# A change to a kernel

A Trainium2 kernel in Tile for eight cores. Each change is traced through the code before it is run; then its result is given, and at the end why.

## The inputs

From the reference program:

~~~python
kernel_name = 'mk_flamingo_gated_d1_seqx_r4_21e41c'
~~~

The reference program's inputs, by name, type and shape, before any split over the cores:

~~~text
x: bfloat16 [8, 256, 512]
ctx_2048: bfloat16 [8, 256, 512]
g_xattn: bfloat16 [1]
g_ffn: bfloat16 [1]
L0_ffn_norm_w: bfloat16 [512]
L0_ffn_gate_w: bfloat16 [16, 512]
L0_ffn_gate_b: bfloat16 [16]
L0_ffn_w1: bfloat16 [16, 1024, 512]
L0_ffn_b1: bfloat16 [16, 1024]
L0_ffn_w2: bfloat16 [16, 512, 512]
L0_ffn_b2: bfloat16 [16, 512]
~~~

## The kernel

This version passes the check below.

~~~python
from contextlib import nullcontext
from concourse import bass, mybir
from concourse.libnrt import PhysicalAddress, get_dma_mask_from_physical, logical_to_physical_core_id
BF = mybir.dt.bfloat16
F32 = mybir.dt.float32
I32 = mybir.dt.int32
U32 = mybir.dt.uint32
ALU = mybir.AluOpType
ACT = mybir.ActivationFunctionType
AX = mybir.AxisListType
GROUP = [list(range(8))]
SILU_CAP = 11.914 / (1.0 + 2.718281828459045 ** -11.914)
def input_shard_spec():
    e8 = ("core_a", "core_b", "hbm")
    return {
        "x": (e8, None, None),
        "ctx_2048": (e8, None, None),
        "L0_ffn_w1": (e8, None, None),
        "L0_ffn_b1": (e8, None),
        "L0_ffn_w2": (e8, None, None),
    }
def kernel(tc, ins, outs):
    nc = tc.nc
    x, ctx = ins["x"], ins["ctx_2048"]
    w1, w2, b1, b2 = ins["L0_ffn_w1"], ins["L0_ffn_w2"], ins["L0_ffn_b1"], ins["L0_ffn_b2"]
    out = outs[0]
    NT = 1024
    DUMP = 512
    t_all = nc.dram_tensor("t_all", [2 * NT, 512], BF)
    dacc = [nc.dram_tensor(f"dacc{b}", [NT + DUMP, 512], BF) for b in range(2)]
    PE = mybir.EngineType.PE
    SYNC = mybir.DependencyInfo(mybir.DependencyClass.Sync, mybir.DependencyReason.DATA)
    NOSYNC = mybir.DependencyInfo(mybir.DependencyClass.NoSync, mybir.DependencyReason.DATA)
    with (
        tc.sbuf_pool(name="const", bufs=1) as cp,
        tc.sbuf_pool(name="work", bufs=2) as wp,
        tc.sbuf_pool(name="wstage", bufs=1) as wsp,
        tc.sbuf_pool(name="moe", bufs=2) as mp,
        tc.psum_pool(name="psmm", bufs=1) as pmm,
    ):
        x_sb = cp.tile([128, 2, 512], BF, name="x_sb")
        c_sb = cp.tile([128, 2, 512], BF, name="c_sb")
        for b in range(2):
            nc.sync.dma_start(out=x_sb[:, b], in_=x[0].rearrange("(p b) f -> p b f", b=2)[:, b])
        nc.scalar.dma_start(out=c_sb[:], in_=ctx[0].rearrange("(p b) f -> p b f", b=2))
        gx = cp.tile([128, 2], BF, name="gx")
        nw4 = cp.tile([4, 128], BF, name="nw4")
        gw = cp.tile([16, 512], BF, name="gw")
        gb = cp.tile([1, 16], BF, name="gb")
        b1r = cp.tile([8, 256], BF, name="b1r")
        b2s = cp.tile([16, 512], BF, name="b2s")
        w1s = wsp.tile([128, 2, 4, 1024], BF, name="w1s")
        w2s = wsp.tile([128, 2, 4, 512], BF, name="w2s")
        nc.scalar.dma_start(out=gx[:, 0:1], in_=ins["g_xattn"][:].unsqueeze(0).to_broadcast([128, 1]))
        nc.scalar.dma_start(out=gx[:, 1:2], in_=ins["g_ffn"][:].unsqueeze(0).to_broadcast([128, 1]))
        nc.sync.dma_start(out=nw4[:], in_=ins["L0_ffn_norm_w"][:].rearrange("(k p) -> k p", p=128))
        nc.sync.dma_start(out=gw[:], in_=ins["L0_ffn_gate_w"][:, :])
        nc.sync.dma_start(out=gb[:], in_=ins["L0_ffn_gate_b"][:].unsqueeze(0))
        nc.sync.dma_start(out=b1r[:], in_=b1[:, :].rearrange("e (c q) -> (e c) q", q=256))
        def load_w1(e, c0, c1):
            return nc.sync.dma_start(out=w1s[:, e, c0:c1], in_=w1[e].rearrange("(c p t) h -> p c (t h)", p=128, t=2)[:, c0:c1])
        def load_w2(e):
            return nc.sync.dma_start(out=w2s[:, e], in_=w2[e].rearrange("(q p) i -> p q i", p=128))
        load_w1(0, 0, 4)
        load_w2(0)
        load_w1(1, 0, 4)
        nc.sync.dma_start(out=b2s[:], in_=b2[:, :])
        NB = 6
        banks = [pmm.tile([128, 512], F32, name=f"mm{i}") for i in range(8)]
        mms, trs = banks[:NB], banks[NB:]
        turn = [0, 0]
        warm = cp.tile([128, 512], BF, name="warm")
        nc.vector.memset(warm[:], 0.5)
        for i in range(8):
            nc.tensor.matmul(banks[i][:], lhsT=warm[:, 0:128], rhs=warm[:], start=True, stop=True)
        def keep_warm(n, data, behind=None, bank=None):
            bank = next_mm() if bank is None else mms[bank][:]
            for _ in range(n):
                i = nc.tensor.matmul(bank, lhsT=data[:, 0:128], rhs=data, start=True, stop=True)
                if behind is not None:
                    tc.add_manual_dep(i.ins, behind.ins.name, NOSYNC, reason="order")
        def next_mm():
            turn[0] += 1
            return mms[turn[0] % NB][:]
        def next_tr():
            turn[1] += 1
            return trs[turn[1] % 2][:]
        def next_bf():
            return next_mm().bitcast(BF)
        onesb = cp.tile([128, 128], BF, name="onesb")
        nc.vector.memset(onesb[:], 1.0)
        mhalf = cp.tile([128, 4], F32, name="mhalf")
        nc.vector.memset(mhalf[:], -0.5)
        ident = cp.tile([128, 128], BF, name="ident")
        tri = cp.tile([128, 128], BF, name="tri")
        nc.gpsimd.affine_select(out=ident[:], in_=onesb[:], pattern=[[-1, 128]], compare_op=ALU.is_equal, fill=0.0, base=0, channel_multiplier=1)
        MAGIC = 12582912.0
        tilef = cp.tile([128, 128], BF, name="tilef")
        nc.vector.memset(tilef[:], 1.0 / 128)
        trif = cp.tile([128, 128], BF, name="trif")
        nc.gpsimd.affine_select(out=trif[:], in_=tilef[:], pattern=[[1, 128]], compare_op=ALU.is_gt, fill=0.0, base=0, channel_multiplier=-1)
        tr_ = nc.vector.scalar_tensor_tensor(out=tri[:], in0=ident[:], scalar=64.5 / 128, in1=trif[:], op0=ALU.mult, op1=ALU.add)
        iotf = cp.tile([128, 128], F32, name="iotf")
        nc.gpsimd.iota(iotf[:], pattern=[[1, 128]], base=0, channel_multiplier=0, allow_small_or_imprecise_dtypes=True)
        iota = cp.tile([128, 128], BF, name="iota")
        io_ = nc.vector.tensor_scalar(out=iota[:], in0=iotf[:], scalar1=-1.0 / 128, scalar2=63.5 / 128, op0=ALU.mult, op1=ALU.add)
        hio = cp.tile([128, 8], F32, name="hio")
        nc.gpsimd.iota(hio[:], pattern=[[1, 8]], base=-4095, channel_multiplier=0, allow_small_or_imprecise_dtypes=True)
        hi_ = nc.vector.tensor_scalar(out=hio[:], in0=hio[:], scalar1=MAGIC, scalar2=None, op0=ALU.add)
        vals = cp.tile([128, 2, 2, 8, 3], BF, name="vals")
        for b in range(2):
            nc.gpsimd.iota(vals[:, b, :, :, 0], pattern=[[0, 2], [128, 8]], base=b * NT, channel_multiplier=0, allow_small_or_imprecise_dtypes=True)
            nc.gpsimd.iota(vals[:, b, :, :, 2], pattern=[[0, 2], [0, 8]], base=0, channel_multiplier=1, allow_small_or_imprecise_dtypes=True)
        dump = cp.tile([128, 2, 4], F32, name="dump")
        nc.gpsimd.iota(dump[:], pattern=[[0, 2], [128, 4]], base=NT, channel_multiplier=1, allow_small_or_imprecise_dtypes=True)
        thr = cp.tile([1, 4, 4], F32, name="thr")
        nc.gpsimd.iota(thr[:], pattern=[[0, 4], [128, 4]], base=0, channel_multiplier=0, allow_small_or_imprecise_dtypes=True)
        zero = cp.tile([128, 512], BF, name="zero")
        nc.gpsimd.memset(zero[:], 0.0)
        def order(inst, *befores):
            for o in befores:
                tc.add_manual_dep(inst.ins, o.ins.name, NOSYNC, reason="order")
            return inst
        def clear(b, row, rows, behind):
            zd = nc.sync.dma_start(out=dacc[b][row : row + rows, :].rearrange("(p a) f -> p a f", p=128), in_=zero[:].unsqueeze(1).to_broadcast([128, rows // 128, 512]))
            tc.add_manual_dep(zd.ins, behind.ins.name, SYNC, reason="clear later")
        junk = cp.tile([128, 16], BF, name="junk")
        nc.scalar.activation(out=junk[:], in_=onesb[:, 0:16], func=ACT.Tanh)
        th = cp.tile([128, 2], F32, name="th")
        nc.scalar.activation(out=th[:], in_=gx[:], func=ACT.Tanh)
        thh = cp.tile([128, 1], F32, name="thh")
        nc.scalar.activation(out=thh[:], in_=th[:, 0:1], func=ACT.Copy, scale=0.5)
        st = wp.tile([128, 2, 6], F32, name="stx")
        mvx = wp.tile([128, 2, 2], F32, name="mvx")
        rsx = wp.tile([128, 2], F32, name="rsx")
        vex = wp.tile([128, 2], F32, name="vex")
        q_sb = cp.tile([128, 2, 512], BF, name="q_sb")
        for b in range(2):
            order(nc.vector.bn_stats(out=st[:, b], in_=x_sb[:, b]), *(before if b else (hi_, io_, tr_)))
            nc.vector.bn_aggr(out=mvx[:, b], in_=st[:, b])
            before = (nc.vector.tensor_scalar(out=vex[:, b : b + 1], in0=mvx[:, b, 1:2], scalar1=1e-5, scalar2=None, op0=ALU.add),)
            pw_ = nc.gpsimd.tensor_tensor(out=rsx[:, b : b + 1], in0=vex[:, b : b + 1], in1=mhalf[:, 0:1], op=ALU.pow)
            nc.vector.tensor_scalar(out=q_sb[:, b], in0=x_sb[:, b], scalar1=mvx[:, b, 0:1], scalar2=rsx[:, b : b + 1], op0=ALU.subtract, op1=ALU.mult)
        vt = cp.tile([128, 4, 256], BF, name="vt")
        pvt = next_bf()
        for i in range(4):
            for b in range(2):
                nc.tensor.transpose(pvt[:, i * 256 + b * 128 : i * 256 + b * 128 + 128], c_sb[:, b, i * 128 : i * 128 + 128], ident[:])
        nc.scalar.activation(out=vt[:].rearrange("p a b -> p (a b)"), in_=pvt, func=ACT.Copy, scale=thh[:, 0:1])
        s_sb = cp.tile([128, 4, 512], BF, name="s_sb")
        pss = [next_mm() for i in range(4)]
        for b in range(2):
            for i in range(4):
                qk = nc.tensor.matmul(pss[i], lhsT=q_sb[:, b, i * 128 : i * 128 + 128], rhs=c_sb[:, b], start=b == 0, stop=b == 1)
        for i in range(4):
            tanh = nc.scalar.activation(out=s_sb[:, i], in_=pss[i], func=ACT.Tanh, scale=1.0 / 32.0)
        psmall = next_bf()
        nc.tensor.transpose(psmall[:, 0:4], nw4[:], ident[0:4, 0:4])
        for k in range(4):
            nc.tensor.transpose(psmall[:, 16 + k * 16 : 32 + k * 16], gw[:, k * 128 : k * 128 + 128], ident[0:16, 0:16])
        for tt in range(2):
            nc.tensor.transpose(psmall[:, 96 + tt * 8 : 104 + tt * 8], b1r[:].rearrange("q (p t) -> q t p", t=2)[:, tt], ident[0:8, 0:8])
        nw = cp.tile([128, 4], F32, name="nw")
        order(nc.scalar.activation(out=nw[:], in_=psmall[:, 0:4], func=ACT.Copy), tanh)
        gwt = cp.tile([128, 4, 16], BF, name="gwt")
        for k in range(4):
            nc.scalar.activation(out=gwt[:, k], in_=psmall[:, 16 + k * 16 : 32 + k * 16], func=ACT.Copy, scale=nw[:, k : k + 1])
        b1a = cp.tile([128, 8], F32, name="b1a")
        b1b = cp.tile([128, 8], F32, name="b1b")
        order(nc.scalar.activation(out=b1a[:], in_=psmall[:, 96:104], func=ACT.Copy, scale=1.702), tanh)
        order(nc.scalar.activation(out=b1b[:], in_=psmall[:, 104:112], func=ACT.Copy, bias=1.0), tanh)
        x1 = cp.tile([128, 2, 512], F32, name="x1")
        st1 = wp.tile([128, 2, 6], F32, name="st1")
        mv1 = wp.tile([128, 2, 2], F32, name="mv1")
        vv = wp.tile([128, 2, 2], F32, name="vv")
        rr = wp.tile([128, 2, 2], F32, name="rr")
        t_sb = cp.tile([128, 2, 512], BF, name="t_sb")
        svt = cp.tile([128, 2], F32, name="svt")
        mean1 = cp.tile([128, 2], F32, name="mean1")
        pos_ = []
        for b in range(2):
            po = next_mm()
            order(nc.tensor.matmul(po, lhsT=ident[:], rhs=x_sb[:, b], start=True, stop=False), qk)
            for i in range(4):
                pv = nc.tensor.matmul(po, lhsT=vt[:, i, b * 128 : b * 128 + 128], rhs=s_sb[:, i], start=False, stop=i == 3)
                if b == 1 and i > 0:
                    order(pv, pv0)
            pv0 = pv
            pos_.append(po)
        def normalize(b, stats_after=(), t_after=()):
            order(nc.vector.bn_stats(out=st1[:, b], in_=pos_[b]), *stats_after)
            nc.vector.bn_aggr(out=mv1[:, b], in_=st1[:, b])
            vi = nc.vector.tensor_scalar(out=vv[:, b, 0:1], in0=mv1[:, b, 1:2], scalar1=1.0 + 1e-5, scalar2=1e-10, op0=ALU.mult, op1=ALU.add)
            nc.gpsimd.tensor_tensor(out=rr[:, b, 0:1], in0=vv[:, b, 0:1], in1=mhalf[:, 0:1], op=ALU.pow)
            ti = order(nc.vector.tensor_scalar(out=t_sb[:, b], in0=pos_[b], scalar1=mv1[:, b, 0:1], scalar2=rr[:, b, 0:1], op0=ALU.subtract, op1=ALU.mult), *t_after)
            return vi, ti
        gall = [cp.tile([16, 128], BF, name=f"gall{b}") for b in range(2)]
        gt = [cp.tile([16, 128], BF, name=f"gt{b}") for b in range(2)]
        CW = 256
        delta = [[cp.tile([128, 8, CW], BF, name=f"delta{b}{w}") for w in range(2)] for b in range(2)]
        oall = [[cp.tile([128, 8, 512], BF, name="oall0")], [cp.tile([128, 8, CW], BF, name=f"oall1{w}") for w in range(2)]]
        base = cp.tile([128, 2, 512], F32, name="base")
        fin = cp.tile([128, 2, 512], BF, name="fin")
        with tc.collective(
            replica_groups=GROUP, sems=12,
            shared_outs=[t_all[0:NT, :], t_all[NT:, :], gall[0][:], gall[1][:], *[t[:] for g in (delta, oall) for h in g for t in h]],
        ) as cc:
            tt_sb = cp.tile([128, 2, 4, 128], BF, name="tt_sb")
            lg = cp.tile([128, 2, 24], F32, name="lg")
            NEG = -3.0e38
            nc.vector.memset(lg[:], NEG)
            g16 = cp.tile([128, 2, 16], BF, name="g16")
            gsum = wp.tile([128, 2], F32, name="gsum")
            grec = wp.tile([128, 2], F32, name="grec")
            v8 = wp.tile([128, 2, 8], F32, name="v8")
            nv = wp.tile([128, 2], F32, name="nv")
            rp = wp.tile([128, 2, 24], F32, name="rp")
            mk = wp.tile([128, 2, 16], F32, name="mk")
            ex = wp.tile([128, 2, 16], F32, name="ex")
            exm = wp.tile([128, 2, 16], F32, name="exm")
            gbank = {}
            def logits(b):
                gbank[b] = next_mm()
                bank = gbank[b]
                ptt = bank.bitcast(BF)[:, 0:512]
                for k in range(4):
                    nc.tensor.transpose(ptt[:, k * 128 : k * 128 + 128], t_sb[:, b, k * 128 : k * 128 + 128], ident[:])
                nc.vector.tensor_copy(out=tt_sb[:, b].rearrange("p a b -> p (a b)"), in_=ptt)
                plg = bank[:, 256:272]
                for k in range(4):
                    nc.tensor.matmul(plg, lhsT=tt_sb[:, b, k], rhs=gwt[:, k], start=k == 0, stop=False)
                pl = nc.tensor.matmul(plg, lhsT=onesb[0:1, :], rhs=gb[:], start=False, stop=True)
                return pl
            def gate_top(b, before=()):
                plg = gbank[b][:, 256:272]
                order(nc.vector.max(out=v8[:, b], in_=plg), *before)
                nc.vector.tensor_scalar(out=nv[:, b : b + 1], in0=v8[:, b, 0:1], scalar1=-1.0, scalar2=None, op0=ALU.mult)
                nc.vector.tensor_copy(out=lg[:, b, 0:16], in_=plg)
                nc.vector.memset(v8[:, b, 4:8], NEG)
                exi = nc.scalar.activation(out=ex[:, b], in_=plg, func=ACT.Exp, bias=nv[:, b : b + 1])
                nc.vector.match_replace(out=rp[:, b], in_to_replace=v8[:, b], in_values=lg[:, b], imm_value=NEG)
                return exi, nc.vector.tensor_tensor(out=mk[:, b], in0=lg[:, b, 0:16], in1=rp[:, b, 0:16], op=ALU.not_equal)
            def gate_norm(b, before=(), before_pe=(), before_copy=()):
                order(nc.vector.scalar_tensor_tensor(out=exm[:, b], in0=ex[:, b], scalar=1.0, in1=mk[:, b], op0=ALU.mult, op1=ALU.mult, accum_out=gsum[:, b : b + 1]), *before)
                nc.vector.reciprocal(out=grec[:, b : b + 1], in_=gsum[:, b : b + 1])
                nc.vector.tensor_scalar(out=g16[:, b], in0=exm[:, b], scalar1=grec[:, b : b + 1], scalar2=None, op0=ALU.mult)
                pgt = gbank[b].bitcast(BF)[0:16, 640:768]
                pt = order(nc.tensor.transpose(pgt, g16[:, b], ident[:]), *before_pe)
                return order(nc.vector.tensor_copy(out=gt[b][:], in_=pgt), *before_copy), pt
            def send_t(b):
                return cc.remote_dma_broadcast_einops(t_all[b * NT : b * NT + NT, :], t_sb[:, b], remote_sem=cc.sems[b], repeat="R p f -> S (R p) f")
            def send_g(b):
                return cc.remote_dma_broadcast_einops(gall[b][:], gt[b][:], remote_sem=cc.sems[2 + 9 * b], rearrange="R (S e) t -> S (R e) t")
            vi0, _ = normalize(0)
            incs = [send_t(0)]
            pl0 = logits(0)
            exi, _ = gate_top(0)
            gtc, pt0 = gate_norm(0)
            gincs = [send_g(0)]
            _, t1 = normalize(1, (vi0,), (gtc,))
            pl1 = logits(1)
            incs.append(send_t(1))
            tc.add_manual_dep(load_w2(1).ins, t1.ins.name, SYNC, reason="the tokens first")
            cc.wait_inc(cc.sems[2], gincs[0], acquire=[gall[0][:]])
            cc.wait_inc(cc.sems[0], incs[0], acquire=[t_all[0:NT, :]])
            psv = next_mm()
            for b in range(2):
                for i in range(4):
                    nc.tensor.matmul(psv[:, b : b + 1], lhsT=vt[:, i, b * 128 : b * 128 + 128], rhs=onesb[:, 0:1], start=i == 0, stop=i == 3)
            nc.scalar.activation(out=svt[:], in_=psv[:, 0:2], func=ACT.Copy)
            w1t = cp.tile([128, 2, 4, 2, 512], BF, name="w1t")
            w2t = cp.tile([128, 2, 4, 512], BF, name="w2t")
            def flip_w1(e, k, behind=None, want_pe=False):
                pw = next_tr().bitcast(BF)
                for tt in range(2):
                    for c in range(4):
                        f = nc.tensor.transpose(pw[:, tt * 512 + c * 128 : tt * 512 + c * 128 + 128], w1s[:, e, c, tt * 512 + k * 128 : tt * 512 + k * 128 + 128], ident[:])
                        if behind is not None:
                            tc.add_manual_dep(f.ins, behind.ins.name, NOSYNC, reason="later weights")
                dst = w1t[:, e, k].rearrange("p t i -> p (t i)")
                wi = nc.scalar.activation(out=dst, in_=pw, func=ACT.Copy, scale=nw[:, k : k + 1])
                return f if want_pe else wi
            def flip_w2(e, k2, behind=None, want_pe=False):
                pw = next_tr().bitcast(BF) if e == 0 else next_bf()
                for kk in range(2):
                    for q in range(4):
                        k = k2 * 2 + kk
                        f = nc.tensor.transpose(pw[:, kk * 512 + q * 128 : kk * 512 + q * 128 + 128], w2s[:, e, q, k * 128 : k * 128 + 128], ident[:])
                        if behind is not None:
                            tc.add_manual_dep(f.ins, behind.ins.name, NOSYNC, reason="later weights")
                dst = w2t[:, e, k2 * 2 : k2 * 2 + 2].rearrange("p k d -> p (k d)")
                if e == 1:
                    return nc.vector.tensor_scalar(out=dst, in0=pw, scalar1=1.0 / 1.702, scalar2=None, op0=ALU.mult)
                wi = nc.scalar.activation(out=dst, in_=pw, func=ACT.Copy, scale=1.0 / 1.702)
                return f if want_pe else wi
            for k in range(4):
                wi = flip_w1(0, k, pv if k < 2 else pl0)
                if k >= 2:
                    order(wi, exi)
            keep_warm(2, warm[:], pl0, 0)
            wi = order(flip_w2(0, 0, pt0), wi)
            keep_warm(2, warm[:], pt0, 0)
            for b in range(2):
                order(nc.scalar.activation(out=x1[:, b], in_=pos_[b], func=ACT.Identity, bias=svt[:, b : b + 1]), wi)
            m = cp.tile([128, 2, 8, 2], BF, name="m")
            hr = cp.tile([128, 2, 2, 8], F32, name="hr")
            lo = cp.tile([128, 2, 2, 8], F32, name="lo")
            hi = cp.tile([128, 2, 2, 8], F32, name="hi")
            def marks(b, behind=()):
                pg = next_bf()[:, 0:16]
                mt = order(nc.tensor.transpose(pg, gall[b][:], ident[0:16, 0:16]), *behind)
                pg = pg.rearrange("p (r e) -> p r e", e=2)
                md = nc.vector.tensor_scalar(out=m[:, b], in0=pg, scalar1=0.0, scalar2=None, op0=ALU.is_gt)
                nc.vector.tensor_copy(out=vals[:, b, :, :, 1].rearrange("p e r -> p r e"), in_=pg)
                return mt, md
            def rank(b, then=()):
                pp = next_mm()[:, 0:16].rearrange("p (r e) -> p r e", e=2)
                order(nc.tensor.matmul(pp.rearrange("p r e -> p (r e)"), lhsT=tri[:], rhs=m[:, b].rearrange("p r e -> p (r e)"), start=True, stop=False, skip_group_check=True), *then)
                for r in range(7):
                    pre = nc.tensor.matmul(pp[:, r + 1 : 8], lhsT=tilef[:], rhs=m[:, b, r].unsqueeze(1).to_broadcast([128, 7 - r, 2]), start=False, stop=r == 6, skip_group_check=True)
                hrb, lob, hib = (t[:, b].rearrange("p e r -> p r e") for t in (hr, lo, hi))
                nc.vector.tensor_scalar(out=hrb, in0=pp, scalar1=MAGIC, scalar2=None, op0=ALU.add)
                nc.vector.scalar_tensor_tensor(out=lob, in0=hrb, scalar=-MAGIC, in1=pp, op0=ALU.add, op1=ALU.subtract)
                nc.vector.scalar_tensor_tensor(out=hib, in0=m[:, b], scalar=-4096.0, in1=hrb, op0=ALU.mult, op1=ALU.add)
                return pre
            mt0, md0 = marks(0)
            exi1, mk1 = gate_top(1, (md0,))
            order(nc.scalar.activation(out=junk[:], in_=ex[:, 1], func=ACT.Silu), exi1)
            pre = rank(0)
            flip_w1(1, 0, pl1)
            f11 = flip_w1(1, 1, pre, True)
            keep_warm(3, warm[:], f11, 5)
            amat = cp.tile([128, 2, 2, 8, 128], BF, name="amat")
            hsel = cp.tile([128, 2, 2, 8, 8], BF, name="hsel")
            rmat = cp.tile([128, 2, 2, 8, 3, 8], BF, name="rmat")
            lst = cp.tile([128, 2, 2, 2, 8], F32, name="lst")
            none = cp.tile([128, 2, 2, 8], F32, name="none")
            sidx = cp.tile([128, 2, 2, 8], U32, name="sidx")
            gidx = cp.tile([128, 2, 2, 8], U32, name="gidx")
            def select(b, e, behind=None):
                insts = [nc.vector.tensor_tensor(
                    out=hsel[:, b, e], in0=hio[:].unsqueeze(1).to_broadcast([128, 8, 8]), in1=hi[:, b, e].unsqueeze(2).to_broadcast([128, 8, 8]), op=ALU.is_equal)]
                if (b, e) == (0, 0):
                    nc.gpsimd.tensor_scalar(out=amat[:, b, e, 7], in0=iota[:], scalar1=lo[:, b, e, 7:8], scalar2=None, op0=ALU.is_equal)
                nc.gpsimd.tensor_tensor(
                    out=rmat[:, b, e], in0=hsel[:, b, e].unsqueeze(2).to_broadcast([128, 8, 3, 8]),
                    in1=vals[:, b, e].unsqueeze(3).to_broadcast([128, 8, 3, 8]), op=ALU.mult)
                for r in range(8 if (b, e) != (0, 0) else 7):
                    insts.append((nc.gpsimd if (b, e) == (1, 1) else nc.vector).tensor_scalar(out=amat[:, b, e, r], in0=iota[:], scalar1=lo[:, b, e, r : r + 1], scalar2=None, op0=ALU.is_equal))
                if behind is not None:
                    for it in insts:
                        tc.add_manual_dep(it.ins, behind.ins.name, NOSYNC, reason="later list")
                return insts
            def places(b, e, behind={}):
                pl = next_mm()[:, 0:16]
                for r in range(8):
                    rm = rmat[:, b, e, r].rearrange("p c h -> p (c h)")
                    order(nc.tensor.matmul(pl, lhsT=amat[:, b, e, r], rhs=rm[:, 0:16], start=r == 0, stop=False, skip_group_check=True), *behind.get(r, ()))
                    lm = nc.tensor.matmul(pl[:, 0:8], lhsT=amat[:, b, e, r], rhs=rm[:, 16:24], start=False, stop=r == 7, skip_group_check=True)
                last = nc.vector.tensor_copy(out=gidx[:, b, e], in_=pl[:, 0:8])
                nc.vector.tensor_copy(out=lst[:, b, e].rearrange("p c h -> p (c h)"), in_=pl)
                nc.vector.scalar_tensor_tensor(out=none[:, b, e], in0=lst[:, b, e, 1], scalar=0.0, in1=dump[:].rearrange("p a h -> p (a h)"), op0=ALU.is_le, op1=ALU.mult)
                nc.vector.scalar_tensor_tensor(out=sidx[:, b, e], in0=lst[:, b, e, 0], scalar=-float(b * NT), in1=none[:, b, e], op0=ALU.add, op1=ALU.max)
                return last, lm
            a00 = select(0, 0)
            i00, l00 = places(0, 0)
            _, pt1 = gate_norm(1, (a00[-1],), (f11,))
            flip_w1(1, 2, l00)
            keep_warm(1, warm[:], l00, 5)
            SEGS = [(0, 0), (0, 1), (1, 0), (1, 1)]
            xgs, gis = {}, []
            def gather(b, e, tiles=range(4)):
                xgs = []
                for ti in tiles:
                    xg = mp.tile([128, 512], BF, name="xg", bufs=8)
                    gi = nc.gpsimd.indirect_dma_start(
                        out=xg[:], out_offset=None, in_=t_all[0 : NT + b * NT, :], in_offset=bass.IndirectOffsetOnAxis(ap=gidx[:, b, e, ti : ti + 1], axis=0))
                    gis.append(gi)
                    xgs.append(xg)
                return xgs
            xgs[0] = gather(*SEGS[0], [0])
            gincs.append(send_g(1))
            order(cc.last_trigger, gis[0])
            xgs[0] += gather(*SEGS[0], [1, 2, 3])
            cf = cp.tile([1, 4], F32, name="cf")
            cmx = cp.tile([1, 1], I32, name="cmx")
            extf = cp.tile([1, 18], F32, name="extf")
            exti = cp.tile([1, 18], I32, name="exti")
            def extents(b, *behind):
                ptot = next_mm()[:, 0:2]
                for r in range(8):
                    nc.tensor.matmul(ptot, lhsT=onesb[:], rhs=m[:, b, r], start=r == 0, stop=r == 7, skip_group_check=True)
                own, at = cf[:, b * 2 : b * 2 + 2], b * 9
                order(nc.vector.tensor_copy(out=own, in_=ptot[0:1, :]), *behind)
                ext4 = extf[:, at : at + 8].rearrange("p (a b) -> p a b", b=4)
                nc.vector.tensor_tensor(out=ext4, in0=own.unsqueeze(2).to_broadcast([1, 2, 4]), in1=thr[:, 0:2], op=ALU.is_gt)
                nc.vector.tensor_scalar(out=extf[:, at : at + 8], in0=extf[:, at : at + 8], scalar1=511.0, scalar2=1.0, op0=ALU.mult, op1=ALU.add)
                nc.vector.tensor_scalar(out=ext4[:, :, 0], in0=own, scalar1=1.0, scalar2=512.0, op0=ALU.max, op1=ALU.min)
                src = (0, 13)[b]
                nc.vector.tensor_scalar(out=extf[:, at + 8 : at + 9], in0=extf[:, src : src + 1], scalar1=-256.0, scalar2=1.0, op0=ALU.add, op1=ALU.max)
                nc.vector.tensor_copy(out=exti[:, at : at + 9], in_=extf[:, at : at + 9])
            ENG = {"pe": (nc.tensor, PE), "act": (nc.scalar, mybir.EngineType.Activation), "dve": (nc.vector, mybir.EngineType.DVE)}
            sreg, moves = {}, {}
            def load_extents(idxs):
                for nm, (eng, typ) in ENG.items():
                    regs = nc.values_load_multi_w_load_instructions(
                        exti[0:1, idxs[0] : idxs[-1] + 1], engines=(typ,), min_val=1, max_val=512, skip_runtime_bounds_check_because="clamped to [1, 512] on DVE")[1]
                    use = [i for i in idxs if nm == "pe" or i in (0, 4, 8, 9, 13, 17)]
                    for g in range(0, len(use), 4):
                        ids = use[g : g + 4]
                        for i in ids:
                            sreg[nm, i] = eng.shape_register(i)
                        mv = eng.move_shape([sreg[nm, i] for i in ids], [[(1, regs[i - idxs[0]])] for i in ids])
                        for i in ids:
                            moves[nm, i] = mv
            extents(0, i00)
            select(0, 1)
            cc.wait_inc(cc.sems[11], gincs[1], acquire=[gall[1][:]])
            f13 = flip_w1(1, 3, l00, True)
            f21 = flip_w2(0, 1, l00, True)
            keep_warm(1, warm[:], f21, 5)
            mt1, _ = marks(1, (l00,))
            next_mm()
            next_mm()
            i01, l01 = places(0, 1, {2: (f13,), 6: (f21,)})
            pre1 = rank(1, (l01,))
            next_mm()
            load_extents(list(range(9)))
            select(1, 0)
            xts, acts = {}, {}
            x0 = [cp.tile([128, 4, n], BF, name=f"x0{h}") for h, n in enumerate((128, 128, 256))]
            xgs[1] = gather(*SEGS[1])
            for q in range(8):
                clear(0, q * 128, 128, gis[q])
            def after(inst, nm, idx):
                tc.add_manual_dep(inst.ins, moves[nm, idx].ins.name, mybir.DependencyInfo(mybir.DependencyClass.NoSync, mybir.DependencyReason.DATA), reason="shape register")
            def matmul(out, lhsT, rhs, k, idx):
                if idx is None:
                    return nc.tensor.matmul(out, lhsT=lhsT, rhs=rhs, start=k == 0, stop=k == 3)
                else:
                    after(nc.tensor.matmul(out.shape_from_register(sreg["pe", idx]), lhsT=lhsT, rhs=rhs.shape_from_register(sreg["pe", idx]), start=k == 0, stop=k == 3), "pe", idx)
            def flip_tile(xt, xg, ti, on_dve=False):
                pt = next_tr().bitcast(BF)[:, 0:512].rearrange("p (k s) -> p k s", k=4)
                for k in range(4):
                    f = nc.tensor.transpose(pt[:, k], xg[:, k * 128 : k * 128 + 128], ident[:])
                if on_dve:
                    nc.vector.tensor_copy(out=xt[:, 0:2, ti * 128 : ti * 128 + 128], in_=pt[:, 0:2])
                    nc.scalar.activation(out=xt[:, 2:4, ti * 128 : ti * 128 + 128], in_=pt[:, 2:4], func=ACT.Copy)
                else:
                    nc.scalar.activation(out=xt[:, :, ti * 128 : ti * 128 + 128], in_=pt, func=ACT.Copy)
                return f
            def xt_tile():
                return mp.tile([128, 4, 512], BF, name="xt", bufs=2)
            def act_tile():
                return mp.tile([128, 4, 512], BF, name="act", bufs=2)
            gcs = [cp.tile([128, 512], BF, name=f"gc{i}") for i in range(3)]
            bbs = [cp.tile([128, 512], BF, name=f"bb{i}") for i in range(3)]
            for t in gcs + bbs:
                order(nc.gpsimd.memset(t[:], 0.0), pw_)
            gturn = [0]
            def hidden(dst, pab, biases, g, aps_of=None, marks=None, on_act=False):
                gturn[0] += 1
                width = dst.shape[-1]
                gc, bb = gcs[gturn[0] % 3][:, 0:width], bbs[gturn[0] % 3][:, 0:width]
                part = aps_of or (lambda ap, eng: ap)
                i1 = nc.scalar.activation(out=part(g, "act"), in_=part(pab[0], "act"), func=ACT.Silu, scale=1.702, bias=biases[0])
                if on_act:
                    ib = nc.scalar.activation(out=part(bb, "act"), in_=part(pab[1], "act"), func=ACT.Identity, bias=biases[1])
                    if marks is not None:
                        after(ib, "act", marks)
                    i2 = nc.vector.tensor_scalar(out=part(bb, "dve"), in0=part(bb, "dve"), scalar1=8.0, scalar2=-6.0, op0=ALU.min, op1=ALU.max)
                else:
                    i2 = nc.vector.tensor_scalar(out=part(bb, "dve"), in0=part(pab[1], "dve"), scalar1=biases[1], scalar2=8.0, op0=ALU.add, op1=ALU.min)
                i3 = nc.vector.tensor_scalar(out=part(gc, "dve"), in0=part(g, "dve"), scalar1=SILU_CAP, scalar2=None, op0=ALU.min)
                first_acts[0] = (i2, i3)
                if marks is not None:
                    after(i1, "act", marks)
                    after(i2, "dve", marks)
                    after(i3, "dve", marks)
                if on_act:
                    return nc.vector.tensor_tensor(out=dst, in0=bb, in1=gc, op=ALU.mult)
                return nc.vector.scalar_tensor_tensor(out=dst, in0=bb, scalar=-6.0, in1=gc, op0=ALU.max, op1=ALU.mult)
            last_act, first_acts = [None], [None]
            def mlp1(b, e, xt, act, io, half=None, on_act=False):
                c0, width = (0, 512) if half is None else ((0, 128), (128, 128), (256, 256), (0, 256))[half]
                dyn = half in (None, 2)
                seg = b * 9 + e * 4 if half is None else b * 9 + 8
                x_at = c0 if xt.shape[-1] == 512 else 0
                pab = []
                for tt in range(2):
                    pa = next_mm()[:, 0:width]
                    for k in range(4):
                        mm = matmul(pa, w1t[:, e, k, tt, io * 128 : io * 128 + 128], xt[:, k, x_at : x_at + width], k, seg if dyn else None)
                    pab.append(pa)
                g = mp.tile([128, 512], BF, name="g", bufs=3)[:, 0:width]
                j = e * 4 + io
                last_act[0] = hidden(
                    act[:, io, c0 : c0 + width], pab, (b1a[:, j : j + 1], b1b[:, j : j + 1]), g,
                    (lambda ap, eng: ap.shape_from_register(sreg[eng, seg])) if dyn else None, seg if dyn else None, on_act)
                return mm
            def mlp2(b, e, act, tiles, first=0, when=nullcontext, mid=512):
                seg = b * 9 + e * 4
                pys = {ti: next_mm() for ti in tiles}
                for ti, k in [(ti, k) for ti in tiles for k in range(4)]:
                    matmul(pys[ti], act[:, k, ti * 128 : ti * 128 + 128], w2t[:, e, k], k, seg + ti if ti > 0 else None)
                for ti in tiles:
                    yt = mp.tile([128, 512], BF, name="yt", bufs=4)
                    nc.scalar.activation(out=yt[:, 0:mid], in_=pys[ti][:, 0:mid], func=ACT.Copy, scale=lst[:, b, e, 1, ti : ti + 1])
                    if mid < 512:
                        nc.vector.tensor_scalar(out=yt[:, mid:], in0=pys[ti][:, mid:], scalar1=lst[:, b, e, 1, ti : ti + 1], scalar2=None, op0=ALU.mult)
                    with when():
                        sc = nc.gpsimd.indirect_dma_start(
                            out=dacc[b][:, :], out_offset=bass.IndirectOffsetOnAxis(ap=sidx[:, b, e, ti : ti + 1], axis=0), in_=yt[:], in_offset=None,
                            compute_op=ALU.add,
                        )
                    key = f"sc{b}{e}"
                    tc.add_to_no_dep_group(key, sc.ins)
                    if ti != first:
                        tc.declare_no_dep(sc.ins, group=key, reason="tiles of one expert scatter to distinct rows")
            def overflow():
                gov = cp.tile([128, 2, 2, 4], U32, name="gov")
                gat = cp.tile([128, 2, 2, 4], F32, name="gat")
                sov = [cp.tile([128, 2, 2, 4], U32, name=f"sov{b}") for b in range(2)]
                for b in range(2):
                    nc.vector.tensor_copy(out=gov[:, :, b], in_=gidx[:, b, :, 4:8])
                    nc.vector.tensor_copy(out=gat[:, :, b], in_=lst[:, b, :, 1, 4:8])
                    nc.vector.tensor_copy(out=sov[b][:, :, b], in_=sidx[:, b, :, 4:8])
                    nc.vector.tensor_copy(out=sov[b][:, :, 1 - b], in_=dump[:])
                flat = lambda t: t[:].rearrange("p e b t -> p (e b t)")
                w1f = w1t[:].rearrange("p e k t i -> p (e k t i)")
                w2f = w2t[:].rearrange("p e k d -> p (e k d)")
                xg = cp.tile([128, 512], BF, name="xgo")
                xt = cp.tile([128, 4, 128], BF, name="xto")
                act = cp.tile([128, 4, 128], BF, name="acto")
                yt = cp.tile([128, 512], BF, name="yto")
                gcol = cp.tile([128, 1], U32, name="gcol")
                scol = [cp.tile([128, 1], U32, name=f"scol{b}") for b in range(2)]
                with tc.For_i(0, 2, 1) as e:
                    with tc.For_i(0, 8, 1) as j:
                        at = bass.ds(e * 8 + j, 1)
                        nc.vector.tensor_copy(out=gcol[:], in_=flat(gov)[:, at])
                        for b in range(2):
                            nc.vector.tensor_copy(out=scol[b][:], in_=flat(sov[b])[:, at])
                        nc.gpsimd.indirect_dma_start(out=xg[:], out_offset=None, in_=t_all[:, :], in_offset=bass.IndirectOffsetOnAxis(ap=gcol[:], axis=0))
                        flip_tile(xt, xg, 0)
                        for io in range(4):
                            pab = []
                            for tt in range(2):
                                pa = next_mm()[:, 0:128]
                                for k in range(4):
                                    nc.tensor.matmul(pa, lhsT=w1f[:, bass.ds(e * 4096 + (k * 1024 + tt * 512 + io * 128), 128)], rhs=xt[:, k], start=k == 0, stop=k == 3)
                                pab.append(pa)
                            g = mp.tile([128, 128], BF, name="go", bufs=1)
                            jo = bass.ds(e * 4 + io, 1)
                            hidden(act[:, io], pab, (b1a[:, jo], b1b[:, jo]), g[:])
                        py = next_mm()
                        for k in range(4):
                            nc.tensor.matmul(py, lhsT=act[:, k], rhs=w2f[:, bass.ds(e * 2048 + k * 512, 512)], start=k == 0, stop=k == 3)
                        nc.scalar.activation(out=yt[:], in_=py, func=ACT.Copy, scale=flat(gat)[:, at])
                        for b in range(2):
                            nc.gpsimd.indirect_dma_start(
                                out=dacc[b][:, :], out_offset=bass.IndirectOffsetOnAxis(ap=scol[b][:], axis=0), in_=yt[:], in_offset=None,
                                compute_op=ALU.add,
                            )
            xincs = {}
            def send(b):
                for w in range(2):
                    xincs[b, w] = cc.remote_dma_broadcast_einops(delta[b][w][:], dacc[b][0:NT, w * CW : w * CW + CW], remote_sem=cc.sems[3 + 2 * b + w], rearrange="R (S p) f -> S p R f")
            def receive(b):
                for w in range(2):
                    cc.wait_inc(cc.sems[3 + 2 * b + w], xincs[b, w], acquire=[delta[b][w][:]], acquire_for_writing=[dacc[b][0:NT, :]])
            def to_rank0(b, w, cols):
                for arm in tc.SwitchCoreId([mybir.EngineType.Pool]):
                    rank = arm.logical % 8
                    dst = PhysicalAddress.from_phys(logical_to_physical_core_id(arm.logical - rank, arm.node_id_4), node_id=arm.node_id_4)
                    masks = [
                        get_dma_mask_from_physical(logical_to_physical_core_id(arm.logical - rank + r, arm.node_id_4), logical_to_physical_core_id(arm.logical - rank, arm.node_id_4))
                        for r in range(8)
                    ]
                    sem = cc.sems[7 + 2 * b + w]
                    cc.remote_dma(oall[b][w][:, rank], fin[:, b, cols], remote_sem=sem, pid=dst.pnc, routing_id=dst.rid, dma_engine_mask=masks[rank])
                    if rank == 0:
                        cc.wait_inc(sem, sum(bin(m).count("1") for m in masks), acquire=[oall[b][w][:]])
            NV = 2
            part1 = cp.tile([128, 2, CW], BF, name="part1")
            part2 = cp.tile([128, 2, CW], F32, name="part2")
            def piece(b, w, total, rest):
                cols = slice(w * CW, w * CW + CW)
                return nc.vector.scalar_tensor_tensor(out=fin[:, b, cols], in0=total, scalar=th[:, 1:2], in1=rest, op0=ALU.mult, op1=ALU.add)
            part4 = cp.tile([128, 4, 2, CW], BF, name="part4")
            half0 = cp.tile([128, 2, 512], BF, name="half0")
            whole0 = cp.tile([128, 512], F32, name="whole0")
            def fours0():
                for w in range(2):
                    last4 = order(nc.vector.tensor_tensor(out=part4[:, :, w], in0=delta[0][w][:, 0:4], in1=delta[0][w][:, 4:8], op=ALU.add), last_act[0])
                return last4
            def sums0():
                flat = lambda t: t.rearrange("p r w c -> p r (w c)")
                order(nc.vector.tensor_tensor(out=half0[:], in0=flat(part4[:, 0:2]), in1=flat(part4[:, 2:4]), op=ALU.add), last_act[0])
                nc.vector.tensor_tensor(out=whole0[:], in0=half0[:, 0], in1=half0[:, 1], op=ALU.add)
                nc.vector.scalar_tensor_tensor(out=fin[:, 0], in0=whole0[:], scalar=th[:, 1:2], in1=base[:, 0], op0=ALU.mult, op1=ALU.add)
            def sums1(w):
                d = delta[1][w]
                pd = next_mm()[:, 0:CW]
                for r in range(8 - NV):
                    nc.tensor.matmul(pd, lhsT=ident[:], rhs=d[:, r], start=r == 0, stop=r == 7 - NV)
                rest = part2[:, w]
                first = nc.vector.tensor_tensor(out=part1[:, w], in0=d[:, 6], in1=d[:, 7], op=ALU.add)
                if w == 1:
                    tc.add_manual_dep(first.ins, done1.ins.name, NOSYNC, reason="first columns first")
                nc.vector.scalar_tensor_tensor(out=rest, in0=part1[:, w], scalar=th[:, 1:2], in1=base[:, 1, w * CW : w * CW + CW], op0=ALU.mult, op1=ALU.add)
                return piece(1, w, pd, rest)
            def store(b, w, cols):
                to_rank0(b, w, cols)
                with tc.If(pid == 0):
                    nc.sync.dma_start(out=out[:, :, :].rearrange("r (p b) f -> p b r f", b=2)[:, b, :, cols], in_=oall[b][w][:])
            pid = nc.sync.partition_id()
            def step(s, extra=None, hooks={}):
                acts[s] = act_tile()
                if s + 1 < 4:
                    xts[s + 1] = xt_tile()
                for i in range(4):
                    if s + 1 < 4 and i == 3:
                        flip_tile(xts[s + 1], xgs[s + 1][3], 3)
                    mlp1(*SEGS[s], xts[s], acts[s], i)
                    if s + 1 < 4 and i < 3:
                        flip_tile(xts[s + 1], xgs[s + 1][i], i)
                    if i < 2:
                        mlp2(*SEGS[s - 1], acts[s - 1], [2 * i])
                    if s == 1 and i == 0:
                        load_extents(list(range(9, 18)))
                    if s == 2 and i == 0:
                        check_overflow()
                    if i < 2:
                        mlp2(*SEGS[s - 1], acts[s - 1], [2 * i + 1])
                    if extra:
                        extra.pop(0)()
                    if s == 1 and i < 2:
                        flip_w2(1, i)
                    if i in hooks:
                        hooks[i]()
            acts[0], xts[1] = act_tile(), xt_tile()
            flip_tile(x0[0], xgs[0][0], 0)
            flip_tile(x0[1], xgs[0][1], 0)
            for h in range(3):
                for i in range(4):
                    mm = mlp1(*SEGS[0], x0[h], acts[0], i, h)
                    if h == 0 and i % 2 == 1:
                        flip_tile(x0[2], xgs[0][2 + i // 2], i // 2)
                    if h == 1 and i == 1:
                        places(1, 0)
                        cc.wait_inc(cc.sems[1], incs[1], acquire=[t_all[NT:, :]])
                        xgs[2] = gather(*SEGS[2])
                        for q in range(4):
                            clear(1, q * 256, 256, gis[8 + q])
                        for it in select(1, 1):
                            if it.ins.engine == mybir.EngineType.Pool:
                                order(it, gis[11])
                    if (h, i) == (1, 2):
                        extents(1)
                        nc.vector.tensor_reduce(out=cmx[:], in_=cf[:], op=ALU.max, axis=AX.X)
                    early = [(1, 0), (1, 1), (1, 3), (2, 0)]
                    if (h, i) in early:
                        flip_tile(xts[1], xgs[1][early.index((h, i))], early.index((h, i)))
            def last_list():
                places(1, 1)
                xgs[3] = gather(*SEGS[3])
            def base_scales():
                nc.vector.tensor_scalar(out=vv[:, :, 1], in0=mv1[:, :, 1], scalar1=1e-5, scalar2=None, op0=ALU.add)
                nc.gpsimd.tensor_tensor(out=rr[:, :, 1], in0=vv[:, :, 1], in1=mhalf[:, 0:2], op=ALU.pow)
                nc.vector.tensor_tensor(out=mean1[:], in0=mv1[:, :, 0], in1=svt[:], op=ALU.add)
            ybs = [cp.tile([128, 512], F32, name=f"yb{b}") for b in range(2)]
            def base_y(b):
                order(nc.vector.tensor_scalar(out=ybs[b][:], in0=x1[:, b], scalar1=mean1[:, b : b + 1], scalar2=rr[:, b, 1:2], op0=ALU.subtract, op1=ALU.mult), last_act[0])
            def base_b2(b):
                pb = next_mm()
                nc.tensor.matmul(pb, lhsT=gt[b][:], rhs=b2s[:], start=True, stop=True)
                nc.vector.tensor_tensor(out=ybs[b][:], in0=ybs[b][:], in1=pb, op=ALU.add)
            def base_x(b):
                nc.vector.scalar_tensor_tensor(out=base[:, b], in0=ybs[b][:], scalar=th[:, 1:2], in1=x1[:, b], op0=ALU.mult, op1=ALU.add)
            nothing = lambda: None
            base_ops = [base_scales] + [lambda f=f, b=b: f(b) for b in range(2) for f in (base_y, base_b2, base_x)]
            base_ops[3:3] = [nothing, nothing]
            def check_overflow():
                ovf = nc.values_load(cmx[0:1, 0:1], min_val=0, max_val=NT)
                with tc.If(ovf > 512):
                    overflow()
                tc.no_sync_barrier()
            step(1, base_ops, {1: last_list})
            step(2, base_ops, {1: lambda: send(0)})
            acts[3] = act_tile()
            filled = nc.values_load(exti[0:1, 16:17], engines=(mybir.EngineType.Pool,), min_val=1, max_val=512)
            def first_piece(i):
                mlp1(*SEGS[3], xts[3], acts[3], i, 3, i in (0, 1))
            def second_piece(i):
                mlp1(*SEGS[3], xts[3], acts[3], i, 2, i < 2)
            def rows_of(s, ti):
                mlp2(*SEGS[s], acts[s], [ti], 0)
            def last_rows():
                mlp2(*SEGS[3], acts[3], [3], 0, lambda: tc.If(filled > 1))
            first_piece(0)
            rows_of(2, 0)
            rows_of(2, 1)
            receive(0)
            first_piece(1)
            last4 = fours0()
            base_ops.pop(0)()
            rows_of(2, 2)
            rows_of(2, 3)
            first_piece(2)
            for it in first_acts[0]:
                order(it, last4)
            first_piece(3)
            for it in first_acts[0]:
                order(it, last4)
            second_piece(0)
            second_piece(1)
            second_piece(2)
            rows_of(3, 0)
            second_piece(3)
            rows_of(3, 1)
            sums0()
            mlp2(*SEGS[3], acts[3], [2], 0, mid=256)
            store(0, 0, slice(0, 512))
            tc.no_sync_barrier()
            last_rows()
            keep_warm(22, warm[:])
            send(1)
            receive(1)
            for w in range(2):
                done1 = sums1(w)
                store(1, w, slice(w * CW, w * CW + CW))
~~~

## The check

Each version is built for the chip and then run in the instruction-level simulator with its race detector on. The run must end, and the outputs must be finite and agree with the reference within bounds. A version can fail by a data race, a semaphore race, a deadlock, NaN or inf, wrong values, a read of memory that it has not written, or a refusal by the build. The simulator fills memory that was never written with NaN and refuses most reads of bytes that still belong to an earlier tile. Tile gives a tile its slot at its first write; tiles of one tag take their slots in the order in which the code first writes them, while other ready work may be reordered; a deadlock over slots is found when the kernel is built. The race detector takes semaphore waits and drains, with what follows from them, as order. Queue order serves between TensorE's matmuls and transposes, except in the row-tile case below; on another engine it does not order a compute instruction's write after an earlier compute instruction's read, whatever the distance. It also counts as data races, when nothing orders them, two engines on one PSUM bank and 32-partition quadrant, reads included; two matmuls from different row tiles of one tiling mode into one bank and quadrant; and two Pool instructions in which different Q7 cores both read or both write the same 16 partitions, the cores being counted from each operand's start partition. A wait on an engine's compute instruction covers its earlier compute instructions. Most reads of SBUF or PSUM bytes last written under another tensor's name are refused, padding included.

## Change 1, to the kernel above

~~~diff
--- before.py
+++ after.py
@@ -505,9 +505,12 @@
                     matmul(pys[ti], act[:, k, ti * 128 : ti * 128 + 128], w2t[:, e, k], k, seg + ti if ti > 0 else None)
                 for ti in tiles:
                     yt = mp.tile([128, 512], BF, name="yt", bufs=4)
-                    nc.scalar.activation(out=yt[:, 0:mid], in_=pys[ti][:, 0:mid], func=ACT.Copy, scale=lst[:, b, e, 1, ti : ti + 1])
+                    ya = nc.scalar.activation(out=yt[:, 0:mid], in_=pys[ti][:, 0:mid], func=ACT.Copy, scale=lst[:, b, e, 1, ti : ti + 1])
+                    yd = None
                     if mid < 512:
-                        nc.vector.tensor_scalar(out=yt[:, mid:], in0=pys[ti][:, mid:], scalar1=lst[:, b, e, 1, ti : ti + 1], scalar2=None, op0=ALU.mult)
+                        tc.add_to_no_dep_group("columns", ya.ins)
+                        yd = nc.vector.tensor_scalar(out=yt[:, mid:], in0=pys[ti][:, mid:], scalar1=lst[:, b, e, 1, ti : ti + 1], scalar2=None, op0=ALU.mult)
+                        tc.declare_no_dep(yd.ins, group="columns", reason="other columns")
                     with when():
                         sc = nc.gpsimd.indirect_dma_start(
                             out=dacc[b][:, :], out_offset=bass.IndirectOffsetOnAxis(ap=sidx[:, b, e, ti : ti + 1], axis=0), in_=yt[:], in_offset=None,
@@ -517,6 +520,7 @@
                     tc.add_to_no_dep_group(key, sc.ins)
                     if ti != first:
                         tc.declare_no_dep(sc.ins, group=key, reason="tiles of one expert scatter to distinct rows")
+                return yd
             def overflow():
                 gov = cp.tile([128, 2, 2, 4], U32, name="gov")
                 gat = cp.tile([128, 2, 2, 4], F32, name="gat")
@@ -596,8 +600,11 @@
                 return last4
             def sums0():
                 flat = lambda t: t.rearrange("p r w c -> p r (w c)")
-                order(nc.vector.tensor_tensor(out=half0[:], in0=flat(part4[:, 0:2]), in1=flat(part4[:, 2:4]), op=ALU.add), last_act[0])
-                nc.vector.tensor_tensor(out=whole0[:], in0=half0[:, 0], in1=half0[:, 1], op=ALU.add)
+                half = order(nc.vector.tensor_tensor(out=half0[:], in0=flat(part4[:, 0:2]), in1=flat(part4[:, 2:4]), op=ALU.add), last_act[0])
+                order(half, last4)
+                yd = mlp2(*SEGS[3], acts[3], [2], 0, mid=256)
+                whole = nc.vector.tensor_tensor(out=whole0[:], in0=half0[:, 0], in1=half0[:, 1], op=ALU.add)
+                order(whole, yd)
                 nc.vector.scalar_tensor_tensor(out=fin[:, 0], in0=whole0[:], scalar=th[:, 1:2], in1=base[:, 0], op0=ALU.mult, op1=ALU.add)
             def sums1(w):
                 d = delta[1][w]
@@ -720,9 +727,7 @@
             second_piece(3)
             rows_of(3, 1)
             sums0()
-            mlp2(*SEGS[3], acts[3], [2], 0, mid=256)
             store(0, 0, slice(0, 512))
-            tc.no_sync_barrier()
             last_rows()
             keep_warm(22, warm[:])
             send(1)
~~~

### Trace

1. The diff, in order.
   - `mlp2`, first hunk: the ACT copy is named `ya`. For `mid < 512`, `ya` joins the group "columns", and the DVE copy `yd` is declared free of dependency on that group. This touches tag `yt` (bufs=4), the PSUM bank `pys[ti]` and `lst`.
   - `mlp2`, second hunk: it now returns `yd`, which is `None` for `mid=512`.
   - `sums0`: `half` gets a queue order behind `last4`. The call `mlp2(*SEGS[3], acts[3], [2], 0, mid=256)` moves inside, and `whole` gets a queue order behind `yd`. This touches `half0`, `whole0`, `part4` and `fin[:, 0]`.
   - Tail: the outer `mlp2` call goes, and so does `tc.no_sync_barrier()` between `store(0, 0, ...)` and `last_rows()`.

2. Names. `sums0` reads `last4`, which it does not assign, so it takes the kernel-level `last4 = fours0()`. That line runs before `sums0()`. The `last4` inside `fours0` is local and is the value returned, the `w == 1` addition. `mlp2`, `acts` and `SEGS` all exist by then. With `mid=256` and `tiles=[2]` the loop makes one trip, so `yd` is an instruction and `order(whole, yd)` finds `yd.ins`. The callers `rows_of` and `last_rows` drop the returned `None`. The Python side closes.

3. Do the new order edges form a cycle?
   - `half` comes after `last_act[0]`, the DVE multiply of `second_piece(3)`, and after `last4`. `last4` comes after the `last_act[0]` of `first_piece(1)`, which is earlier.
   - `half` reads `part4`, all of which `fours0` has written.
   - `yd` needs the four matmuls of tile 2, which need `act[:, k, 256:384]`. Those columns come from `second_piece(0..3)`, traced earlier, since half 2 covers columns 256 to 511.
   - `whole` comes after `half` and `yd`, and `fin[:, 0]` comes after `whole`.
   - Nothing needed by `yd` waits for `whole`. No cycle arises, and each edge lies between DVE instructions, so NoSync edges only fix queue places.

4. Is the data from `half` to `whole` still safe on DVE? `half0` is written by `half` and read by `whole`. That is an ordinary tile dependency, and `order` adds an edge without taking one away. The "columns" group contains only `ya`, so it does not cover this pair. Closed.

5. What did the removed barrier hold?
   - `store(0, 0, ...)` contains Pool code per core, ending on rank 0 with `cc.wait_inc(sem, ...)`, and a sync `tc.If(pid == 0)`.
   - `last_rows` makes matmuls and a `yt` copy outside its `tc.If(filled > 1)` and one scatter inside it.
   - If rank 0's Pool waits first, it needs the other ranks' `fin[:, 0]`. These need only `receive(0)` and `base`, both fed by `send(0)`. No rank needs rank 0's last rows for that.
   - If the scatter block goes first, it needs only local data.
   - `send(1)` reads `dacc[1][0:NT, ...]` and so follows the scatters by tracked dependency. Neither order gives a circular wait.

6. Semaphores. The store for `b=0, w=0` uses `cc.sems[7]`. `send(1)` uses `cc.sems[5]` and `cc.sems[6]`, and the later stores use `cc.sems[9]` and `cc.sems[10]`. No index is shared by the moved pieces, and no increment is added or removed. Closed.

7. Scatter group. Tile 2 of segment (1,1) has key "sc11" and `first=0`, so it is declared free against tiles 0 and 1, as before the move. The scatter reads all of `yt[:]`, columns 0 to 511, so it depends on both writers `ya` and `yd`. The new group includes neither `sc` nor the matmuls. Closed.

8. The split copy with real numbers. `pys[2]` is one `next_mm()`, a `[128, 512]` F32 tile. Each partition holds 512 × 4 = 2048 bytes, exactly one PSUM bank.
   - `ya` on ACT reads `pys[ti][:, 0:256]`: bytes 0 to 1023, partitions 0 to 127.
   - `yd` on DVE reads `pys[ti][:, 256:]`: bytes 1024 to 2047 of the same bank and partitions.
   - Both become ready when the matmul with `k == 3` completes.
   
   Do disjoint columns suffice? The Trainium skill, under PSUM, states that two different engines on one bank and 32-partition quadrant collide, ScalarE read against VectorE read included, whether or not the bytes are the same. All four quadrants are shared here, and the check counts such a pair as a race.

9. What orders `ya` and `yd`?
   - Before the change, the bank tracking of Tile serialized the two engines' accesses within one PSUM tensor, so `yd` came after `ya`.
   - The change puts `ya` in "columns" and then writes `tc.declare_no_dep(yd.ins, group="columns", reason="other columns")`. In `yt` the two writes cover columns 0 to 255 and 256 to 511, which share no bytes. The edge between this pair that matters is therefore the one on the bank, and the declaration asks for it to be dropped.
   - Is there another path? `yd` has no `order` on an ACT instruction after `ya`. `whole` follows `yd`, which says nothing about `ya`. `half`, ahead of `yd`, depends on `part4` and on `last_act[0]`; that last one leads back to the ACT Silu of `second_piece(3)`, which is before `ya`. The read of `lst` is common to both and orders nothing between them.
   
   No wait from ACT past `ya` to DVE, or from DVE past `yd` to ACT, remains before the accesses.

10. Slot of `yt`. `ya` is the first write and takes the slot. The four slots turn over with each tile, so this slot's previous holder was read by an earlier scatter. `yd` formerly followed `ya` and inherited its wait. Whether `yd` gets its own wait on that release is not shown. If it did not, it would be a write racing an old DMA read, a fault of the same class. The printed lines do not settle this one, and the bank finding does not need it.

11. Later reuse of the bank. Any later TensorE writer into it would have to wait for both readers. The declaration names only the `ya`/`yd` pair.

12. Weighing. Names, order edges, semaphores and the removed barrier close. The one open place is the ACT and DVE reads of the two halves of one 2 KiB bank, ready at the same moment and with their serializing edge declared away. A detector that works from waits should report it on any schedule. The remaining doubt is whether the declaration also lifts the bank edge; if that edge stayed, nothing else found would fail. The forecast is a data race in the form of a PSUM bank conflict.

Verdict before the run: it fails with a data race (chance of passing: 17 in 100).

### Result

The version failed with a data race.

~~~text
concourse.bass_interp.WorkerRaceCondition: Worker process crashed during simulation: 1 (exit code 1), 2 (exit code 1), 3 (exit code 1), 5 (exit code 1), 6 (exit code 1), 7 (exit code 1)
Worker 1 raised bass_rust.PsumBankConflict: PSUM bank conflict (core 0): DVE READ(mm0_132) and the earlier Activation READ(mm0_132) both use PSUM bank 0, partitions 0-31, and nothing orders them: the earlier instruction is Activation instruction #97 and engine DVE is only synchronized with Activation instructions through #94. Two engines may not access one 2048-byte PSUM bank within the same 32-partition quadrant at the same time, reads included and whether or not their bytes overlap (here partitions 0-127 on Activation and 0-127 on DVE): the bank is one single-ported RAM per partition and the [cut]
Prior Instruction I-1665 : ACT Activation wait:S[PE_88]>=664 out=[dt.bfloat16@yt_1664_set:[[512, 128], [1, 256]]] in=[dt.float32@mm0_132_set:[[512, 128], [1, 256]], 0, dt.float32@lst_448_set+58:[[64, 128], [1, 1]], 0] func=ActivationFunctionType.Copy  update:S[Activation_88]++1 layer=timed_kernel
Current Instruction I-1666 : DVE TensorScalarPtr wait:S[PE_88]>=664 out=[dt.bfloat16@yt_1664_set+256:[[512, 128], [1, 256]]] in=[dt.float32@mm0_132_set+256:[[512, 128], [1, 256]], dt.float32@lst_448_set+58:[[64, 128], [1, 1]]] op0=AluOpType.mult reverse0=False op1=AluOpType.bypass reverse1=False apply_transpose=False is_tensor_scalar_addr=False is_scalar_tensor_tensor=False is_tensor_tensor_scan=False negate_second_output=False  update:S[DVE_88]++1 layer=timed_kernel
Prior Instruction Traceback:
File "kernel.py", line 729, in kernel
sums0()
F
~~~

## Trying a fix

Steps 8 and 9 found this: `yd`, DVE instruction I-1666, reads `mm0_132` in PSUM bank 0 while synchronized with Activation only through #94; `ya`, I-1665, is #97. The "columns" lines dropped that edge, so this repair gives it back.

~~~diff
--- before.py
+++ after.py
@@ -509,7 +509,5 @@
                     yd = None
                     if mid < 512:
-                        tc.add_to_no_dep_group("columns", ya.ins)
                         yd = nc.vector.tensor_scalar(out=yt[:, mid:], in0=pys[ti][:, mid:], scalar1=lst[:, b, e, 1, ti : ti + 1], scalar2=None, op0=ALU.mult)
-                        tc.declare_no_dep(yd.ins, group="columns", reason="other columns")
                     with when():
                         sc = nc.gpsimd.indirect_dma_start(
~~~

Without the declaration, bank tracking makes `yd` wait for `ya`, as in the passing kernel. The moved `mlp2`, both new queue orders and the removed barrier stay. No tile, bank or semaphore is added, and `half`, `yd`, `whole` form no cycle. The risk left is a second fault behind the crash, from the store and `last_rows()` now being free to interleave; their data and semaphore orders look complete. Chance of passing: 88 in 100.

The patched version passed the check.

The run confirms that restoring Tile's order between `ya` and `yd` removes the conflict, with the moved `mlp2`, both queue orders and the removed barrier in place; the patched version was not run on a chip. The patch cures the fault. It gives up the declared freedom of the two copies to overlap. Keeping that freedom would need the two column halves of `pys[ti]` in separate banks, at the `mlp2` matmuls.

## Why change 1 failed

The rule that decides the case is on the PSUM page of the Trainium skill and in the message: two engines may not use one bank and 32-partition quadrant together, reads and disjoint columns included. The first kernel already split this copy between ACT and DVE. It was protected because it had no `declare_no_dep` there, so Tile's bank tracking made DVE wait for ACT. A chip can be harmed too (not run): the same page measured `PSUM_COLLISION` and wrong data for ScalarE-read against VectorE-read when the two overlap.

The trace in hindsight. The forecast before the first run was right, and steps 8 and 9 decided it. Step 5 is false in two places. "These need only `receive(0)` and `base`, both fed by `send(0)`": `base` comes from the local `base_x`, reading `ybs`, `th` and `x1`, and `fin[:, 0]` also follows `yd` through `order(whole, yd)`. "If rank 0's Pool waits first": `cc.wait_inc` by default holds no engine. Neither touched the finding. The results settle step 12's doubt: the declaration does lift the bank edge. Step 10's `yt` slot question rested on unprinted builder behaviour and stays open for the failing version; in the patched version `yd` again follows `ya`, which takes the slot.

To carry over. When a change declares two instructions on different engines independent because their columns differ, check whether any access of the one and any access of the other share a PSUM bank and 32-partition quadrant with no other wait between them; disjoint columns in the SBUF output do not cover the PSUM input.
